# A change to a kernel

A Trainium2 kernel in raw Bass. Each change is traced through the code before it is run; then its result is given, and at the end why.

## The inputs

The reference program's inputs, by name, type and shape:

~~~text
x: float32 [16, 128, 256]
ctx_2048: float32 [16, 128, 256]
L0_attn_Wq: float32 [256, 256]
L0_attn_bq: float32 [256]
L0_attn_Wk: float32 [64, 256]
L0_attn_bk: float32 [64]
L0_attn_Wv: float32 [64, 256]
L0_attn_bv: float32 [64]
L0_attn_Wo: float32 [256, 256]
L0_attn_bo: float32 [256]
L0_attn_q_gain: float32 [16]
L0_xattn_time_decay: float32 [256]
L0_xattn_time_first: float32 [256]
L0_ffn_up_weight: float32 [1024, 256]
L0_ffn_down_weight: float32 [256, 1024]
L0_ffn_up_scale: float32 [1024]
L0_ffn_down_scale: float32 [256]
L0_ffn_output_scale: float32 [1]
~~~

## The kernel

This version passes the check below. Parts that the changes do not touch are left out, as marked.

~~~python
from contextlib import ExitStack
import numpy as np
import concourse.bass as bass
from concourse import mybir
ALU = mybir.AluOpType
ACT = mybir.ActivationFunctionType
F32 = mybir.dt.float32
F16 = mybir.dt.float16
BF16 = mybir.dt.bfloat16
I32 = mybir.dt.int32
AX_X = mybir.AxisListType.X
B, S, D = 16, 128, 256
H, KVH = 16, 4
HD = D // H
KVD = KVH * HD
NQK = H + KVH
DFF = 1024
T = 2
PAIRS = B // T
NC = D // 128
NJ = DFF // 128
E = D + 2 * KVD
REP = H // KVH
VW = 32
MASKED = -1e30
BLOCKS = NQK // 2
QBLOCKS = H // 2
RMS_EPS = 1.1920929e-07
LN_EPS = 1e-5
LN_MAX = float(D) ** 0.5
DEPTH = 4
PEELED = DEPTH + 1
def first(p):
    return isinstance(p, int) and p == 0
def active(p):
    return not isinstance(p, int) or 0 <= p < PAIRS
def build(nc, x, xT, ctxT, wqkv, bqkv, gains, wo, bo, decay_in, first_in, up, down, up_s, down_s, out_s,
          rope_cos, rope_sin, ident_in, out):
    with ExitStack() as ctx:
        def sb(name, shape, dt=F32):
            return ctx.enter_context(nc.sbuf_tensor(name, shape, dt))
        def sem(name):
            return ctx.enter_context(nc.semaphore(name))
        bank = [ctx.enter_context(nc.psum_tensor(f"bank{n}", [128, 512], F32)) for n in range(8)]
        ring = [bank[6], bank[7]]
        wqkv_sb = sb("wqkv_sb", [128, NC, E])
        wo_sb = sb("wo_sb", [128, NC, D])
        bqk_b = sb("bqk_b", [128, E])
        gain_in = sb("gain_in", [128, T, H])
        gain_b = sb("gain_b", [128, T, NQK])
        bo_b = sb("bo_b", [128, D])
        dsc_b = sb("dsc_b", [128, D])
        osc_b = sb("osc_b", [128, 1])
        cos_sb = sb("cos_sb", [128, HD])
        sin_sb = sb("sin_sb", [128, HD])
        id_f = sb("id_f", [128, 128])
        id_h = sb("id_h", [128, 128], F16)
        id_b = sb("id_b", [128, 128], BF16)
        mask_f = sb("mask_f", [128, REP, S])
        mask_sb = sb("mask_sb", [128, REP, S], BF16)
        up_f = sb("up_f", [128, NC, DFF])
        up_sb = sb("up_sb", [128, NC, DFF], F16)
        dn_f = sb("dn_f", [128, NJ, D])
        dn_sb = sb("dn_sb", [128, NJ, D], BF16)
        ups_sb = sb("ups_sb", [128, NJ])
        ups_pow = sb("ups_pow", [128, NJ])
        ups_man = sb("ups_man", [128, NJ])
        tdec = sb("tdec", [128, NC])
        tdec2 = sb("tdec2", [128, NC])
        tfirst = sb("tfirst", [128, NC])
        e_state = sb("e_state", [128, NC])
# ... lines 72 to 82 left out
        v_new = sb("v_new", [128, T, KVH, HD])
        v_sb = sb("v_sb", [128, T, KVH, VW])
        sq = sb("sq", [128, T * NQK, HD])
        ssum = sb("ssum", [128, T * NQK])
        msq = sb("msq", [128, T * NQK])
        lnms = sb("lnms", [128, T * NQK])
        y0 = sb("y0", [128, T * NQK])
        ysq = sb("ysq", [128, T * NQK])
        vy = sb("vy", [128, T * NQK])
        ny0 = sb("ny0", [128, T * NQK])
        rscale = sb("rscale", [128, T * NQK])
        rope_a = sb("rope_a", [128, T * NQK, HD])
        rope_b = sb("rope_b", [128, T * NQK, HD])
        rot = sb("rot", [128, T * NQK, HD])
        qn = sb("qn", [128, T * NQK, HD])
        stack = sb("stack", [128, T, NQK, 4, HD], F16)
        qT_sb = sb("qT_sb", [128, T, QBLOCKS, 128], F16)
        kT_sb = sb("kT_sb", [128, T, 2, 128], F16)
        probs = sb("probs", [128, KVH, REP, 128])
        prec = sb("prec", [128, T, H])
        att_un = sb("att_un", [128, T, REP, S])
        att = sb("att", [128, T, H, HD])
        attT_sb = sb("attT_sb", [128, NC, T, 128])
        r1 = sb("r1", [128, T, D])
        x1 = sb("x1", [128, T, D])
        stats = [sb(f"stats{n}", [128, T, 6]) for n in range(3)]
        mv = [sb(f"mv{n}", [128, T, 2]) for n in range(3)]
        veps = [sb(f"veps{n}", [128, T]) for n in range(3)]
        rstd = [sb(f"rstd{n}", [128, T]) for n in range(3)]
        ke = sb("ke", [128, 2, NC, T, S])
        state = sb("state", [128, 2 * NC * T * S + 2])
# ... lines 114 to 122 left out
        x2_keep = sb("x2_keep", [128, T, D])
        x2hi = sb("x2hi", [128, NC, T, S], F16)
        x2lo = sb("x2lo", [128, NC, T, S], F16)
        hid = sb("hid", [128, NJ, T * S])
        hid_hi = sb("hid_hi", [128, NJ, T * S], F16)
        hid_lo = sb("hid_lo", [128, NJ, T * S], F16)
        o3 = sb("o3", [128, T, D])
        r3 = sb("r3", [128, T, D])
        outb = sb("outb", [128, T, D])
        names = dict(
            xT_in=16, x_in=16, ctx_in=16, stored=16,
            qkv_mm=2, kT_tr=1, qT_tr=2, scores_mm=8, pv_mm=8, attT_tr=1, wo_mm=1, x1T_tr=1, zT_tr=1,
            x2T_tr=1, un_out=2, un_tr=2, up_mm=4, dn_mm=2,
            qk_out=1, v_out=1, sq_done=1, ssum_done=1, msq_done=1, rscale_done=1, rope_done=3, v_ready=1, ln_rms=1, y0_done=1, ysq_done=1, vy_done=1, ny0_done=1,
            rot_done=1, qn_done=1, hi_done=1, lo_done=1, stack_done=3, kT_out=1, q0_out=1, q1_out=1,
            probs_done=8, prec_done=2, att_done=2, attT_out=1, xb_done=1, r1_done=1, bn1=2, ag1=2, ve1=1,
            rs1=1, x1_done=2, ek_done=2, kv_done=1, now_done=2, scan_done=1, fix_done=1, ratio_done=2,
            ln_done=1, rec0_done=1, guess_done=2, ny_done=1, z_done=1, bn2=2, ag2=2, ve2=1,
            rs2=1, x2_done=2, kept=16, x2hi_done=1, x2lo_done=1, hid_done=8, hidhi_done=4, hidlo_first=2, hidlo_done=2,
            o3_done=1, r3_done=1, bn3=2, ag3=2, ve3=1, rs3=1, out_done=2)
        sems = {n: sem(n) for n in names}
        project_in = sem("project_in")
        norm_in = sem("norm_in")
        params_in = sem("params_in")
        ffn_in = sem("ffn_in")
        signs_done = sem("signs_done")
        consts_done = sem("consts_done")
        setup_dve = sem("setup_dve")
        setup_act = sem("setup_act")
        def done(eng, name, p, k=None):
            eng.wait_ge(sems[name], p * names[name] + (names[name] if k is None else k))
        def freed(eng, name, p, back=1, k=None):
            if not (isinstance(p, int) and p < back):
                done(eng, name, p - back, k)
        def alone(eng):
            eng.nop(nofuse=True)
        project_consts = [(wqkv_sb[:], wqkv), (bqk_b[:], bqkv.partition_broadcast(128))]
        norm_consts = [(cos_sb[:], rope_cos), (sin_sb[:], rope_sin),
                       (gain_in[:, 0, :], gains.partition_broadcast(128)),
                       (gain_in[:, 1, :], gains.partition_broadcast(128))]
        consts = [(id_f[:], ident_in), (wo_sb[:], wo), (tdec[:], decay_in), (tfirst[:], first_in), (ups_sb[:], up_s),
                  (bo_b[:], bo.partition_broadcast(128)),
                  (dsc_b[:], down_s.partition_broadcast(128)), (osc_b[:], out_s.partition_broadcast(128))]
        PROJECT_IN = 16 * len(project_consts)
        NORM_IN = 16 * len(norm_consts)
        PARAMS = 16 * len(consts)
        MIXER_IN = 2
        block = ctx.enter_context(nc.Block())
        def pipeline(eng, step, last_extra=0):
            for i in range(PEELED):
                step(i)
            with eng.Fori(PEELED, PAIRS) as i:
                step(i)
            for i in range(PAIRS, PAIRS + DEPTH):
                step(i)
        @block.sync
        def _(sp):
            sp.dma_start(xT_sb[:], xT[0]).then_inc(sems["xT_in"], 16)
            for dst, src in project_consts:
# ... lines 182 to 190 left out
            def step(i):
                if active(i - 2) and (not isinstance(i, int) or i - 1 < PAIRS):
                    done(sp, "kv_done", i - 2)
                    sp.dma_start(ctxT_sb[:], ctxT[i - 1]).then_inc(sems["ctx_in"], 16)
                if not isinstance(i, int) or i + 1 < PAIRS:
                    done(sp, "qkv_mm", i)
                    sp.dma_start(xT_sb[:], xT[i + 1]).then_inc(sems["xT_in"], 16)
                if active(i - 3):
                    done(sp, "x2_done", i - 3)
                    freed(sp, "r3_done", i - 3)
                    sp.dma_start(x2_keep[:], x2[:]).then_inc(sems["kept"], 16)
                if active(i - 4):
                    done(sp, "out_done", i - 4)
                    sp.dma_start(out[i - 4], outb[:]).then_inc(sems["stored"], 16)
                if not isinstance(i, int) or 1 <= i < PAIRS:
                    done(sp, "xb_done", i - 1)
                    sp.dma_start(x_sb[:], x[i]).then_inc(sems["x_in"], 16)
# ... lines 208 to 215 left out
        def _(pe):
            pe.wait_ge(project_in, PROJECT_IN)
            def heads_to_rows(p):
                done(pe, "stack_done", p)
                freed(pe, "attT_out", p)
                for t in range(T):
                    for b in range(2):
                        mm = nc.tensor.transpose(bank[4].bitcast(F16)[:, (2 * t + b) * 128:(2 * t + b + 1) * 128],
                                                 stack[:, t, H + 2 * b:H + 2 * b + 2, :, :].rearrange("p h r d -> p (h r d)"),
                                                 id_h[:])
                mm.then_inc(sems["kT_tr"], 1)
                for t in (1, 0):
                    freed(pe, "hid_done", p, 3, k=6 + 2 * t)
                    for b in range(QBLOCKS):
                        mm = nc.tensor.transpose(bank[3 * t].bitcast(F16)[:, b * 128:(b + 1) * 128],
                                                 stack[:, t, 2 * b:2 * b + 2, :, :].rearrange("p h r d -> p (h r d)"),
                                                 id_h[:])
                    mm.then_inc(sems["qT_tr"], 1)
            def scores(p, n):
                t, g = n // KVH, n % KVH
                if n == 0:
                    done(pe, "kT_out", p)
                if g == 0:
                    done(pe, f"q{t}_out", p)
                if n >= 2:
                    done(pe, "probs_done", p, n - 1)
                else:
                    freed(pe, "probs_done", p, k=T * KVH - 1 + n)
                r = 64 * (g % 2)
                nc.tensor.matmul(ring[n % 2][:], kT_sb[r:r + 64, t, g // 2, :],
                                 qT_sb[r:r + 64, t, 4 * (g // 2):4 * (g // 2) + 4, :].rearrange("p a b -> p (a b)"),
                                 start=True, stop=False)
                nc.tensor.matmul(ring[n % 2][:], id_b[:], mask_sb[:].rearrange("p j s -> p (j s)"),
                                 start=False, stop=True).then_inc(sems["scores_mm"], 1)
            def products(p, n):
                t, g = n // KVH, n % KVH
                if n == 0:
                    done(pe, "v_ready", p)
                    freed(pe, "x2lo_done", p, 2)
                elif n == KVH:
                    freed(pe, "r1_done", p)
                done(pe, "probs_done", p, n + 1)
                r = VW * g
                nc.tensor.matmul(bank[4 - 2 * t][r:r + VW, :], v_sb[:, t, g, :],
                                 probs[:, g].rearrange("p j s -> p (j s)"),
                                 start=True, stop=True).then_inc(sems["pv_mm"], 1)
            def attention_to_tokens(p, t):
                done(pe, "un_out", p, t + 1)
                for j in range(REP):
                    mm = nc.tensor.transpose(bank[4 - 2 * t][:, j * 128:(j + 1) * 128], att_un[:, t, j, :], id_f[:])
                mm.then_inc(sems["un_tr"], 1)
            def project(p):
                done(pe, "xT_in", p)
                for t in range(T):
                    if not first(p):
                        done(pe, f"q{t}_out", p - 1)
                    for c in range(NC):
                        mm = nc.tensor.matmul(bank[3 * t][:, 0:E], xT_sb[:, c, t, :], wqkv_sb[:, c, :],
                                              start=(c == 0), stop=(c == NC - 1))
                    mm.then_inc(sems["qkv_mm"], 1)
            def attention_to_channels(p):
                done(pe, "att_done", p)
                a = att[:].rearrange("p t h d -> p t (h d)")
                for c in range(NC):
                    for t in range(T):
                        mm = nc.tensor.transpose(bank[4][:, (2 * c + t) * 128:(2 * c + t + 1) * 128],
                                                 a[:, t, c * 128:(c + 1) * 128], id_f[:])
                mm.then_inc(sems["attT_tr"], 1)
            def project_out(p):
                done(pe, "attT_out", p)
                for t in range(T):
                    for c in range(NC):
                        mm = nc.tensor.matmul(bank[2][:, t * D:(t + 1) * D], attT_sb[:, c, t, :], wo_sb[:, c, :],
                                              start=(c == 0), stop=(c == NC - 1))
                mm.then_inc(sems["wo_mm"], 1)
            def mixed_to_tokens(p):
                done(pe, "z_done", p)
                for t in range(T):
                    for c in range(NC):
                        mm = nc.tensor.transpose(bank[5][:, t * D + c * 128:t * D + (c + 1) * 128], zT[:, c, t, :], id_f[:])
                mm.then_inc(sems["zT_tr"], 1)
            def ffn_up(p, i, n):
                if n == 0:
                    done(pe, "x2hi_done", p)
                    done(pe, "x2lo_done", p)
                if n >= 2:
                    done(pe, "hid_done", p, 2 * (n - 1))
                elif active(i):
                    done(pe, "v_out", i)
                elif active(i - 1):
                    done(pe, f"q{n}_out", i - 1)
                else:
                    freed(pe, "hid_done", p, k=2 * (n + 3))
                for s in range(2):
                    j = 2 * n + s
                    m = 0
                    for c in range(NC):
                        for part in (x2hi, x2lo):
                            mm = nc.tensor.matmul(bank[3 * (n % 2)][:, s * T * S:(s + 1) * T * S],
                                                  up_sb[:, c, j * 128:(j + 1) * 128],
                                                  part[:, c, :, :].rearrange("p t s -> p (t s)"),
                                                  start=(m == 0), stop=(m == 2 * NC - 1))
                            m += 1
                mm.then_inc(sems["up_mm"], 1)
            def x1_to_channels(p):
                done(pe, "x1_done", p)
                freed(pe, "x2_done", p)
                for c in range(NC):
                    for t in range(T):
                        mm = nc.tensor.transpose(bank[5][:, (2 * c + t) * 128:(2 * c + t + 1) * 128],
                                                 x1[:, t, c * 128:(c + 1) * 128], id_f[:])
                mm.then_inc(sems["x1T_tr"], 1)
            def x2_to_channels(p, i):
                done(pe, "x2_done", p)
# ... lines 330 to 335 left out
                for c in range(NC):
                    for t in range(T):
                        mm = nc.tensor.transpose(bank[4][:, (2 * c + t) * 128:(2 * c + t + 1) * 128],
                                                 x2[:, t, c * 128:(c + 1) * 128], id_f[:])
                mm.then_inc(sems["x2T_tr"], 1)
            def ffn_down(p, t):
                if t == 0:
                    freed(pe, "o3_done", p)
                for j in range(NJ):
                    if t == 0 and j % 2 == 0:
                        done(pe, "hidhi_done", p, j // 2 + 1)
                        if j < NJ // 2:
                            done(pe, "hidlo_first", p, j // 2 + 1)
                        else:
                            done(pe, "hidlo_done", p, j // 2 - 1)
                    for m, part in enumerate((hid_hi, hid_lo)):
                        mm = nc.tensor.matmul(bank[1][:, t * D:(t + 1) * D], part[:, j, t * S:(t + 1) * S],
                                              dn_sb[:, j, :], start=(j == 0 and m == 0),
                                              stop=(j == NJ - 1 and m == 1))
                mm.then_inc(sems["dn_mm"], 1)
            def step(i):
                if isinstance(i, int) and i == 1:
                    pe.wait_ge(params_in, PARAMS)
                    pe.wait_ge(consts_done, 8)
                if isinstance(i, int) and i == 3:
                    pe.wait_ge(signs_done, 1 + NJ)
                if active(i - 1):
                    heads_to_rows(i - 1)
                if active(i - 4):
                    ffn_down(i - 4, 0)
                if active(i - 3):
                    x2_to_channels(i - 3, i)
                if active(i - 4):
                    ffn_down(i - 4, 1)
                if active(i - 2):
                    x1_to_channels(i - 2)
                if active(i - 1):
                    scores(i - 1, 0)
                    scores(i - 1, 1)
                if active(i):
                    project(i)
                if active(i - 1):
                    for n in range(4):
                        scores(i - 1, n + 2)
                        products(i - 1, n)
                if active(i - 3):
                    ffn_up(i - 3, i, 0)
                if active(i - 1):
                    scores(i - 1, 6)
                    products(i - 1, 4)
                    attention_to_tokens(i - 1, 0)
                    scores(i - 1, 7)
                    products(i - 1, 5)
                if active(i - 3):
                    ffn_up(i - 3, i, 1)
                if active(i - 1):
                    products(i - 1, 6)
                    products(i - 1, 7)
                if active(i - 3):
                    ffn_up(i - 3, i, 2)
                if active(i - 1):
                    attention_to_tokens(i - 1, 1)
                if active(i - 3):
                    ffn_up(i - 3, i, 3)
                if active(i - 1):
                    attention_to_channels(i - 1)
                if active(i - 2):
                    mixed_to_tokens(i - 2)
                if active(i - 1):
                    project_out(i - 1)
            pipeline(pe, step)
        @block.scalar
        def _(act):
            nc.scalar.preload_act_table_set("natural_log_exp_and_others")
            def mixer_constants():
                act.wait_ge(params_in, PARAMS)
                nc.scalar.activation(tdec2[:], tdec[:], ACT.Exp).then_inc(setup_act, 1)
                act.wait_ge(setup_act, 1)
                nc.scalar.activation(tdec[:], tdec2[:], ACT.Exp, scale=-1.0).then_inc(setup_act, 1)
                act.wait_ge(setup_dve, MIXER_IN + 2)
                nc.scalar.activation(e_state[:], u_pos[:], ACT.Exp, scale=-1.0).then_inc(setup_act, 1)
                nc.scalar.activation(e_now[:], u_neg[:], ACT.Exp).then_inc(setup_act, 1)
            def signs():
                act.wait_ge(ffn_in, 32)
                nc.scalar.activation(up_sb[:], up_f[:], ACT.Sign).then_inc(signs_done, 1)
                nc.scalar.activation(dn_f[:], dn_f[:], ACT.Sign).then_inc(setup_act, 1)
            def to_rows(p):
                done(act, "kT_tr", p)
                freed(act, "scores_mm", p)
                nc.scalar.activation(kT_sb[:], bank[4].bitcast(F16)[:, 0:512].rearrange("p (t b s) -> p t b s", t=T, b=2),
                                     ACT.Copy).then_inc(sems["kT_out"], 1)
                done(act, "qT_tr", p)
                nc.scalar.activation(qT_sb[:, 0], bank[0].bitcast(F16)[:].rearrange("p (b s) -> p b s", b=QBLOCKS),
                                     ACT.Copy).then_inc(sems["q0_out"], 1)
            def exps(p, *ns):
                for n in ns:
                    done(act, "scores_mm", p, n + 1)
                    if n >= KVH:
                        done(act, "pv_mm", p, n - KVH + 1)
                    else:
                        freed(act, "pv_mm", p, k=n + KVH + 1)
                    nc.scalar.activation(probs[:, n % KVH].rearrange("p a b -> p (a b)"), ring[n % 2][:], ACT.Exp)\
                        .then_inc(sems["probs_done"], 1)
            def take_products(p, t):
                done(act, "pv_mm", p, KVH * (t + 1))
                freed(act, "un_tr", p, k=t + 1)
                nc.scalar.activation(att_un[:, t].rearrange("p j s -> p (j s)"), bank[4 - 2 * t][:], ACT.Copy)\
                    .then_inc(sems["un_out"], 1)
            def reciprocal_guess(p):
                done(act, "ratio_done", p)
                nc.scalar.activation(lnden[:], ratio[:, 1], ACT.Ln).then_inc(sems["ln_done"], 1)
                done(act, "ln_done", p)
                freed(act, "guess_done", p)
                nc.scalar.activation(rec0[:], lnden[:], ACT.Exp, scale=-1.0).then_inc(sems["rec0_done"], 1)
            def relu(p, n):
                if n == 0:
                    freed(act, "hidlo_first", p)
                    freed(act, "hidlo_done", p)
                    freed(act, "dn_mm", p)
                done(act, "up_mm", p, n + 1)
                for j in (2 * n, 2 * n + 1):
                    nc.scalar.activation(hid[:, j, :], bank[3 * (n % 2)][:, (j % 2) * T * S:(j % 2 + 1) * T * S],
                                         ACT.Relu, scale=ups_man[:, j:j + 1]).then_inc(sems["hid_done"], 1)
            def high_bits(p, n):
                done(act, "hid_done", p, 2 * n + 2)
                nc.scalar.activation(hid_hi[:, 2 * n:2 * n + 2], hid[:, 2 * n:2 * n + 2], ACT.Copy)\
                    .then_inc(sems["hidhi_done"], 1)
            def step(i):
# ... lines 464 to 511 left out
                    high_bits(i - 3, 1)
                if active(i - 1):
                    done(act, "attT_tr", i - 1)
                    freed(act, "wo_mm", i - 1)
                    nc.scalar.activation(attT_sb[:].rearrange("p c t s -> p (c t s)"), bank[4][:], ACT.Copy)\
                        .then_inc(sems["attT_out"], 1)
                if active(i - 3):
                    relu(i - 3, 3)
                if active(i):
                    if active(i - 1):
                        done(act, "pv_mm", i - 1)
                    else:
                        act.wait_ge(consts_done, 8)
                    done(act, "v_out", i)
                    nc.scalar.activation(v_sb[:, :, :, 0:HD], v_new[:], ACT.Copy).then_inc(sems["v_ready"], 1)
                if active(i - 3):
                    high_bits(i - 3, 2)
                    high_bits(i - 3, 3)
                if isinstance(i, int) and i == 0:
                    mixer_constants()
                if isinstance(i, int) and i == 1:
                    signs()
            pipeline(act, step)
        @block.gpsimd
        def _(pool):
            nc.gpsimd.memset(half_neg[:], -0.5).then_inc(consts_done, 1)
            nc.gpsimd.memset(ln_max[:], -LN_MAX).then_inc(consts_done, 1)
            nc.gpsimd.memset(v_sb[:], 1.0).then_inc(consts_done, 1)
            pool.wait_ge(params_in, PARAMS)
            nc.gpsimd.tensor_copy(id_h[:], id_f[:]).then_inc(consts_done, 1)
            nc.gpsimd.tensor_copy(id_b[:], id_f[:]).then_inc(consts_done, 1)
            nc.gpsimd.memset(mask_f[:], 0.0).then_inc(consts_done, 1)
            pool.wait_ge(consts_done, 6)
            nc.gpsimd.affine_select(out=mask_f[:], in_=mask_f[:], compare_op=ALU.is_ge, fill=pool.to_reg(MASKED),
                                    base=0, pattern=[[0, REP], [1, S]], channel_multiplier=-1).then_inc(consts_done, 1)
            pool.wait_ge(consts_done, 7)
            nc.gpsimd.tensor_copy(mask_sb[:], mask_f[:]).then_inc(consts_done, 1)
            pool.wait_ge(consts_done, 8)
            def inverse_root(n, p):
                done(pool, f"ag{n + 1}", p)
                alone(pool)
                nc.gpsimd.tensor_scalar(veps[n][:], mv[n][:, :, 1], LN_EPS, 1.0, ALU.add, ALU.mult)\
                    .then_inc(sems[f"ve{n + 1}"], 1)
                done(pool, f"ve{n + 1}", p)
                nc.gpsimd.tensor_tensor(rstd[n][:], veps[n][:], half_neg[:, 0:T], ALU.pow)\
                    .then_inc(sems[f"rs{n + 1}"], 1)
            def rope_products(p):
                if first(p):
                    pool.wait_ge(norm_in, NORM_IN)
                done(pool, "qk_out", p)
                freed(pool, "qn_done", p)
                half = HD // 2
                c = cos_sb[:].unsqueeze(1).to_broadcast([128, T * NQK, HD])
                nc.gpsimd.tensor_tensor(rope_a[:], qk[:], c, ALU.mult).then_inc(sems["rope_done"], 1)
                for to, of in ((0, half), (half, 0)):
                    s = sin_sb[:, to:to + half].unsqueeze(1).to_broadcast([128, T * NQK, half])
                    nc.gpsimd.tensor_tensor(rope_b[:, :, to:to + half], qk[:, :, of:of + half], s, ALU.mult)\
                        .then_inc(sems["rope_done"], 1)
            def step(i):
                if active(i - 2):
                    inverse_root(0, i - 2)
                    p = i - 2
                    if isinstance(i, int) and i == 2:
                        pool.wait_ge(setup_act, 4)
                    done(pool, "ctx_in", p)
                    done(pool, "ek_done", p)
                    nc.gpsimd.tensor_tensor(ke[:, 0], ke[:, 1], ctxT_sb[:], ALU.mult).then_inc(sems["kv_done"], 1)
                    done(pool, "kv_done", p)
                    freed(pool, "ratio_done", p)
                    for c in range(NC):
                        alone(pool)
                        nc.gpsimd.tensor_scalar(now[:, :, c].rearrange("p a t s -> p a (t s)"),
                                                ke[:, :, c].rearrange("p a t s -> p a (t s)"),
                                                e_now[:, c:c + 1], 1.0, ALU.mult, ALU.mult).then_inc(sems["now_done"], 1)
                if active(i - 4):
                    inverse_root(2, i - 4)
                if active(i):
                    rope_products(i)
                    done(pool, "rope_done", i)
                    nc.gpsimd.tensor_tensor(rot[:], rope_a[:], rope_b[:], ALU.add).then_inc(sems["rot_done"], 1)
                if active(i - 2):
                    done(pool, "rec0_done", i - 2)
                    freed(pool, "ny_done", i - 2)
                    nc.gpsimd.tensor_tensor(newt[:], ratio[:, 1], rec0[:], ALU.mult).then_inc(sems["guess_done"], 1)
                    nc.gpsimd.tensor_tensor(guess[:], ratio[:, 0], rec0[:], ALU.mult).then_inc(sems["guess_done"], 1)
                if active(i - 1):
                    done(pool, "x_in", i - 1)
                    freed(pool, "r1_done", i - 1)
                    nc.gpsimd.tensor_tensor(xb_sb[:], x_sb[:], bo_b[:].unsqueeze(1).to_broadcast([128, T, D]), ALU.add)\
                        .then_inc(sems["xb_done"], 1)
                if active(i - 3):
                    p = i - 3
                    for n in (0, 1):
                        done(pool, "hidhi_done", p, n + 1)
                        nc.gpsimd.tensor_tensor(hid_lo[:, 2 * n:2 * n + 2], hid[:, 2 * n:2 * n + 2],
                                                hid_hi[:, 2 * n:2 * n + 2], ALU.subtract)\
                            .then_inc(sems["hidlo_first"], 1)
                if active(i - 2):
                    inverse_root(1, i - 2)
            pipeline(pool, step)
        @block.vector
        def _(dve):
            dve.wait_ge(project_in, PROJECT_IN)
            def gains_constants():
                nc.vector.memset(gain_b[:], -0.5).then_inc(setup_dve, 1)
                dve.wait_ge(norm_in, NORM_IN)
                dve.wait_ge(setup_dve, 1)
                nc.vector.tensor_scalar(gain_b[:, :, 0:H], gain_in[:], -0.5 * HD ** -0.5, None, ALU.mult)\
                    .then_inc(setup_dve, 1)
                dve.wait_ge(setup_dve, 2)
            def mixer_constants():
                dve.wait_ge(params_in, PARAMS)
                nc.vector.tensor_scalar(u_pos[:], tfirst[:], 0.0, None, ALU.max).then_inc(setup_dve, 1)
                nc.vector.tensor_scalar(u_neg[:], tfirst[:], 0.0, None, ALU.min).then_inc(setup_dve, 1)
                nc.vector.memset(dec_sb[:], 1.0).then_inc(setup_dve, 1)
                nc.vector.memset(state[:], 0.0).then_inc(setup_dve, 1)
                nc.vector.tensor_scalar(ups_pow[:].bitcast(I32), ups_sb[:].bitcast(I32), 0x7F800000, None,
                                        ALU.bitwise_and).then_inc(setup_dve, 1)
                nc.vector.tensor_scalar(ups_man[:].bitcast(I32), ups_sb[:].bitcast(I32), -0x7F800001, 0x3F800000,
                                        ALU.bitwise_and, ALU.bitwise_or).then_inc(setup_dve, 1)
                nc.vector.tensor_scalar(dsc_b[:], dsc_b[:], osc_b[:, 0:1], None, ALU.mult).then_inc(setup_dve, 1)
                dve.wait_ge(setup_act, 2)
                dve.wait_ge(setup_dve, MIXER_IN + 7)
                for c in range(NC):
                    nc.vector.tensor_scalar(dec_sb[:, :, c].rearrange("p a t s -> p a (t s)"),
                                            dec_sb[:, :, c].rearrange("p a t s -> p a (t s)"),
                                            tdec[:, c:c + 1], None, ALU.mult).then_inc(setup_dve, 1)
                dve.wait_ge(setup_dve, MIXER_IN + 9)
                nc.vector.memset(dec_sb[:].rearrange("p a c t s -> p (a c t) s")[:, :, 0:1], 0.0).then_inc(setup_dve, 1)
                dve.wait_ge(setup_dve, MIXER_IN + 10)
            def attend_norm(p, t):
                done(dve, "un_tr", p, t + 1)
                o = bank[4 - 2 * t][:].rearrange("p (j g d) -> p j g d", j=REP, g=KVH)
                nc.vector.reciprocal(prec[:, t].rearrange("p (j g) -> p j g", j=REP), o[:, :, :, HD])\
                    .then_inc(sems["prec_done"], 1)
                done(dve, "prec_done", p, t + 1)
                freed(dve, "attT_tr", p)
                nc.vector.tensor_tensor(att[:, t].rearrange("p (g j) d -> p j g d", g=KVH), o[:, :, :, 0:HD],
                                        prec[:, t].rearrange("p (j g) -> p j g", j=REP).unsqueeze(3)
                                        .to_broadcast([128, REP, KVH, HD]), ALU.mult).then_inc(sems["att_done"], 1)
            def moments(n, p, rows):
                for t in range(T):
                    nc.vector.bn_stats(stats[n][:, t], rows[:, t, :]).then_inc(sems[f"bn{n + 1}"], 1)
                for t in range(T):
                    done(dve, f"bn{n + 1}", p, t + 1)
                    alone(dve)
                    nc.vector.bn_aggr(mv[n][:, t], stats[n][:, t]).then_inc(sems[f"ag{n + 1}"], 1)
            def normed(n, p, rows, to, name):
                done(dve, f"rs{n + 1}", p)
                for t in range(T):
                    nc.vector.tensor_scalar(to[:, t], rows[:, t, :], mv[n][:, t, 0:1], rstd[n][:, t:t + 1],
                                            ALU.subtract, ALU.mult).then_inc(sems[name], 1)
            W = NC * T * S
            def scan(p):
                done(dve, "now_done", p)
                nc.vector.tensor_tensor_scan(state[:, 1:2 * W + 1], dec_sb[:].rearrange("p a c t s -> p (a c t s)"),
                                             ke[:].rearrange("p a c t s -> p (a c t s)"), 0.0, ALU.mult, ALU.add)\
                    .then_inc(sems["scan_done"], 1)
            def mix(p):
                done(dve, "scan_done", p)
                nc.vector.tensor_copy(state[:, 0:2 * W].rearrange("p (n s) -> p n s", s=S)[:, :, 0:1],
                                      ke[:].rearrange("p a c t s -> p (a c t) s")[:, :, 0:1]).then_inc(sems["fix_done"], 1)
                done(dve, "fix_done", p)
                for c in range(NC):
                    nc.vector.scalar_tensor_tensor(
                        ratio[:, :, c].rearrange("p a t s -> p a (t s)"),
                        state[:, 0:2 * W].rearrange("p (a c n) -> p a c n", a=2, c=NC)[:, :, c, :],
                        e_state[:, c:c + 1], now[:, :, c].rearrange("p a t s -> p a (t s)"),
                        ALU.mult, ALU.add).then_inc(sems["ratio_done"], 1)
            def down_weights():
                dve.wait_ge(setup_act, 5)
                for j in range(NJ):
                    nc.vector.tensor_scalar(dn_sb[:, j], dn_f[:, j], ups_pow[:, j:j + 1], None, ALU.mult)\
                        .then_inc(signs_done, 1)
            def newton_rms(p):
                done(dve, "y0_done", p)
                nc.vector.tensor_tensor(ysq[:], y0[:], y0[:], ALU.mult).then_inc(sems["ysq_done"], 1)
                done(dve, "ysq_done", p)
                nc.vector.tensor_tensor(vy[:], ysq[:], msq[:], ALU.mult).then_inc(sems["vy_done"], 1)
                done(dve, "vy_done", p)
                nc.vector.scalar_tensor_tensor(ny0[:], vy[:], 3.0, y0[:], ALU.subtract, ALU.mult)\
                    .then_inc(sems["ny0_done"], 1)
                done(dve, "ny0_done", p)
                nc.vector.tensor_tensor(rscale[:], ny0[:], gain_b[:].rearrange("p t h -> p (t h)"), ALU.mult)\
                    .then_inc(sems["rscale_done"], 1)
            def low_bits(p):
                for n in (2, 3):
                    done(dve, "hidhi_done", p, n + 1)
                    nc.vector.tensor_tensor(hid_lo[:, 2 * n:2 * n + 2], hid[:, 2 * n:2 * n + 2],
                                            hid_hi[:, 2 * n:2 * n + 2], ALU.subtract).then_inc(sems["hidlo_done"], 1)
            def fill_stack(p):
                done(dve, "hi_done", p)
                nc.vector.tensor_tensor(stack[:, :, :, 1, :].rearrange("p t h d -> p (t h) d"), qn[:],
                                        stack[:, :, :, 0, :].rearrange("p t h d -> p (t h) d"), ALU.subtract)\
                    .then_inc(sems["lo_done"], 1)
                done(dve, "lo_done", p)
                nc.vector.tensor_copy(stack[:, :, 0:H, 2:4, :].rearrange("p t h r d -> p t h (r d)"),
                                      stack[:, :, 0:H, 0:2, :].rearrange("p t h r d -> p t h (r d)"))\
                    .then_inc(sems["stack_done"], 1)
                for to, of in ((2, 1), (3, 0)):
                    nc.vector.tensor_copy(stack[:, :, H:NQK, to, :], stack[:, :, H:NQK, of, :])\
                        .then_inc(sems["stack_done"], 1)
            z = bank[5][:].rearrange("p (t d) -> p t d", t=T)
            def step(i):
                if isinstance(i, int) and i == 0:
                    gains_constants()
                if active(i - 2):
# ... lines 719 to 721 left out
                    nc.vector.tensor_tensor(r1[:].rearrange("p t d -> p (t d)"), bank[2][:],
                                            xb_sb[:].rearrange("p t d -> p (t d)"), ALU.add).then_inc(sems["r1_done"], 1)
                    done(dve, "r1_done", p)
                    moments(0, p, r1)
                if active(i - 1):
                    p = i - 1
                    done(dve, "qT_tr", p, 1)
                    freed(dve, "scores_mm", p)
                    nc.vector.tensor_copy(qT_sb[:, 1].rearrange("p b s -> p (b s)"), bank[3].bitcast(F16)[:])\
                        .then_inc(sems["q1_out"], 1)
                if active(i - 2):
                    freed(dve, "x1T_tr", i - 2)
                    normed(0, i - 2, r1, x1, "x1_done")
                if active(i - 3):
                    done(dve, "x2hi_done", i - 3)
                    nc.vector.tensor_tensor(x2lo[:].rearrange("p c t s -> p (c t s)"), bank[4][:],
                                            x2hi[:].rearrange("p c t s -> p (c t s)"), ALU.subtract)\
                        .then_inc(sems["x2lo_done"], 1)
                if active(i - 4):
                    p = i - 4
                    done(dve, "dn_mm", p)
                    freed(dve, "r3_done", p)
                    nc.vector.tensor_tensor(o3[:], bank[1][:].rearrange("p (t d) -> p t d", t=T),
                                            dsc_b[:].unsqueeze(1).to_broadcast([128, T, D]), ALU.mult)\
                        .then_inc(sems["o3_done"], 1)
                    done(dve, "o3_done", p)
                    done(dve, "kept", p)
                    nc.vector.tensor_tensor(r3[:], o3[:], x2_keep[:], ALU.add).then_inc(sems["r3_done"], 1)
                    done(dve, "r3_done", p)
                    moments(2, p, r3)
                if active(i):
                    done(dve, "qkv_mm", i)
                    for t in range(T):
                        ins = nc.vector.tensor_tensor(qk[:, t * NQK:(t + 1) * NQK, :].rearrange("p h d -> p (h d)"),
                                                      bank[3 * t][:, 0:NQK * HD], bqk_b[:, 0:NQK * HD], ALU.add)
                    ins.then_inc(sems["qk_out"], 1)
                    freed(dve, "v_ready", i)
# ... lines 759 to 765 left out
                if active(i):
                    done(dve, "sq_done", i)
                    nc.vector.tensor_reduce(ssum[:], sq[:], AX_X, ALU.add).then_inc(sems["ssum_done"], 1)
                    done(dve, "ssum_done", i)
                    nc.vector.tensor_scalar(msq[:], ssum[:], 1.0 / HD, RMS_EPS, ALU.mult, ALU.add)\
# ... lines 771 to 780 left out
                if active(i):
                    done(dve, "rscale_done", i)
                    done(dve, "rot_done", i)
                    nc.vector.tensor_tensor(qn[:], rot[:], rscale[:].unsqueeze(2).to_broadcast([128, T * NQK, HD]),
                                            ALU.mult).then_inc(sems["qn_done"], 1)
                if active(i - 2):
                    p = i - 2
# ... lines 788 to 815 left out
def kernel(x, ctx_2048, L0_attn_Wq, L0_attn_bq, L0_attn_Wk, L0_attn_bk, L0_attn_Wv, L0_attn_bv, L0_attn_Wo,
# ... lines 817 to 820 left out
    def a(v):
        return np.asarray(v)
# ... lines 823 to 825 left out
    def chunked(w):
        return np.ascontiguousarray(w.reshape(-1, 128, w.shape[1]).transpose(1, 0, 2))
    def to_channels(v):
        return np.ascontiguousarray(a(v).reshape(PAIRS, T, S, NC, 128).transpose(0, 4, 3, 1, 2))
# ... lines 830 to 853 left out
    args = [nc.dram_tensor(f"{n}_dram", v.shape, F32, kind="ExternalInput").ap() for n, v in arrays.items()]
    result = nc.dram_tensor("out_dram", (PAIRS, S, T, D), F32, kind="ExternalOutput").ap()
# ... lines 856 to 860 left out
~~~

## The check

Each version is built for the chip and then run in the instruction-level simulator with its race detector on. The run must end, and the outputs must be finite and agree with the reference within bounds. A version can fail by a data race, a semaphore race, a deadlock, NaN or inf, wrong values, a read of memory that it has not written, or a refusal by the build. The simulator fills memory that was never written with NaN and refuses most reads of bytes that still belong to an earlier tile. The race detector takes semaphore waits and drains, with what follows from them, as order. Queue order serves between TensorE's matmuls and transposes, except in the row-tile case below; on another engine it does not order a compute instruction's write after an earlier compute instruction's read, whatever the distance. It also counts as data races, when nothing orders them, two engines on one PSUM bank and 32-partition quadrant, reads included; two matmuls from different row tiles of one tiling mode into one bank and quadrant; and two Pool instructions in which different Q7 cores both read or both write the same 16 partitions, the cores being counted from each operand's start partition. A wait on an engine's compute instruction covers its earlier compute instructions. Most reads of SBUF or PSUM bytes last written under another tensor's name are refused, padding included.

## Change 1, to the kernel above

~~~diff
--- before.py
+++ after.py
@@ -28,6 +28,7 @@
 RMS_EPS = 1.1920929e-07
 LN_EPS = 1e-5
 LN_MAX = float(D) ** 0.5
+GAIN_LIMIT = 0.0
 DEPTH = 4
 PEELED = DEPTH + 1
 def first(p):
@@ -56,6 +57,9 @@
         id_f = sb("id_f", [128, 128])
         id_h = sb("id_h", [128, 128], F16)
         id_b = sb("id_b", [128, 128], BF16)
+        gain_sq = sb("gain_sq", [128, H])
+        gain_top = sb("gain_top", [128, 1])
+        guard = sb("guard", [128, 1], I32)
         mask_f = sb("mask_f", [128, REP, S])
         mask_sb = sb("mask_sb", [128, REP, S], BF16)
         up_f = sb("up_f", [128, NC, DFF])
@@ -98,6 +102,10 @@
         stack = sb("stack", [128, T, NQK, 4, HD], F16)
         qT_sb = sb("qT_sb", [128, T, QBLOCKS, 128], F16)
         kT_sb = sb("kT_sb", [128, T, 2, 128], F16)
+        maskq_f = sb("maskq_f", [128, REP, S])
+        maskq_sb = sb("maskq_sb", [128, REP, S], BF16)
+        row_max = sb("row_max", [128, T * KVH, REP])
+        shift = sb("shift", [T * H, S])
         probs = sb("probs", [128, KVH, REP, 128])
         prec = sb("prec", [128, T, H])
         att_un = sb("att_un", [128, T, REP, S])
@@ -132,7 +140,7 @@
         names = dict(
             xT_in=16, x_in=16, ctx_in=16, stored=16,
             qkv_mm=2, kT_tr=1, qT_tr=2, scores_mm=8, pv_mm=8, attT_tr=1, wo_mm=1, x1T_tr=1, zT_tr=1,
-            x2T_tr=1, un_out=2, un_tr=2, up_mm=4, dn_mm=2,
+            x2T_tr=1, rows_mm=8, rows_max=8, max_tr=1, shift_done=1, un_out=2, un_tr=2, up_mm=4, dn_mm=2,
             qk_out=1, v_out=1, sq_done=1, ssum_done=1, msq_done=1, rscale_done=1, rope_done=3, v_ready=1, ln_rms=1, y0_done=1, ysq_done=1, vy_done=1, ny0_done=1,
             rot_done=1, qn_done=1, hi_done=1, lo_done=1, stack_done=3, kT_out=1, q0_out=1, q1_out=1,
             probs_done=8, prec_done=2, att_done=2, attT_out=1, xb_done=1, r1_done=1, bn1=2, ag1=2, ve1=1,
@@ -166,7 +174,7 @@
         PROJECT_IN = 16 * len(project_consts)
         NORM_IN = 16 * len(norm_consts)
         PARAMS = 16 * len(consts)
-        MIXER_IN = 2
+        MIXER_IN = 5
         block = ctx.enter_context(nc.Block())
         def pipeline(eng, step, last_extra=0):
             for i in range(PEELED):
@@ -231,7 +239,27 @@
                                                  stack[:, t, 2 * b:2 * b + 2, :, :].rearrange("p h r d -> p (h r d)"),
                                                  id_h[:])
                     mm.then_inc(sems["qT_tr"], 1)
-            def scores(p, n):
+            def row_scores(p):
+                done(pe, "kT_out", p)
+                done(pe, "q0_out", p)
+                done(pe, "q1_out", p)
+                freed(pe, "r1_done", p)
+                for n in range(T * KVH):
+                    t, g = n // KVH, n % KVH
+                    if n >= 1:
+                        done(pe, "rows_max", p, n)
+                    r = 64 * (g % 2)
+                    nc.tensor.matmul(bank[2][:], id_b[:], maskq_sb[:].rearrange("p j s -> p (j s)"),
+                                     start=True, stop=False)
+                    for j in range(REP):
+                        mm = nc.tensor.matmul(bank[2][:, j * S:(j + 1) * S], qT_sb[r:r + 64, t, 4 * (g // 2) + j, :],
+                                              kT_sb[r:r + 64, t, g // 2, :], start=False, stop=(j == REP - 1))
+                    mm.then_inc(sems["rows_mm"], 1)
+                done(pe, "rows_max", p)
+                nc.tensor.transpose(bank[2][0:T * H, 0:S], row_max[:].rearrange("p n j -> p (n j)"), id_f[:])\
+                    .then_inc(sems["max_tr"], 1)
+                done(pe, "shift_done", p)
+            def scores(p, n, guarded):
                 t, g = n // KVH, n % KVH
                 if n == 0:
                     done(pe, "kT_out", p)
@@ -245,8 +273,15 @@
                 nc.tensor.matmul(ring[n % 2][:], kT_sb[r:r + 64, t, g // 2, :],
                                  qT_sb[r:r + 64, t, 4 * (g // 2):4 * (g // 2) + 4, :].rearrange("p a b -> p (a b)"),
                                  start=True, stop=False)
-                nc.tensor.matmul(ring[n % 2][:], id_b[:], mask_sb[:].rearrange("p j s -> p (j s)"),
-                                 start=False, stop=True).then_inc(sems["scores_mm"], 1)
+                mm = nc.tensor.matmul(ring[n % 2][:], id_b[:], mask_sb[:].rearrange("p j s -> p (j s)"),
+                                      start=False, stop=not guarded)
+                if guarded:
+                    for j in range(REP):
+                        h = n * REP + j
+                        mm = nc.tensor.matmul(ring[n % 2][:, j * S:(j + 1) * S],
+                                              id_f[0:T * H, h:h + 1].to_broadcast([T * H, S]), shift[:],
+                                              start=False, stop=(j == REP - 1))
+                mm.then_inc(sems["scores_mm"], 1)
             def products(p, n):
                 t, g = n // KVH, n % KVH
                 if n == 0:
@@ -353,10 +388,42 @@
                                               dn_sb[:, j, :], start=(j == 0 and m == 0),
                                               stop=(j == NJ - 1 and m == 1))
                 mm.then_inc(sems["dn_mm"], 1)
+            guard_flag = []
+            def attend(i, guarded):
+                if active(i - 1):
+                    scores(i - 1, 0, guarded)
+                    scores(i - 1, 1, guarded)
+                if active(i):
+                    project(i)
+                if active(i - 1):
+                    for n in range(4):
+                        scores(i - 1, n + 2, guarded)
+                        products(i - 1, n)
+                if active(i - 3):
+                    ffn_up(i - 3, i, 0)
+                if active(i - 1):
+                    scores(i - 1, 6, guarded)
+                    products(i - 1, 4)
+                    attention_to_tokens(i - 1, 0)
+                    scores(i - 1, 7, guarded)
+                    products(i - 1, 5)
+                if active(i - 3):
+                    ffn_up(i - 3, i, 1)
+                if active(i - 1):
+                    products(i - 1, 6)
+                    products(i - 1, 7)
+                if active(i - 3):
+                    ffn_up(i - 3, i, 2)
+                if active(i - 1):
+                    attention_to_tokens(i - 1, 1)
+                if active(i - 3):
+                    ffn_up(i - 3, i, 3)
             def step(i):
                 if isinstance(i, int) and i == 1:
                     pe.wait_ge(params_in, PARAMS)
-                    pe.wait_ge(consts_done, 8)
+                    pe.wait_ge(consts_done, 11)
+                    pe.wait_ge(setup_dve, MIXER_IN)
+                    guard_flag.append(pe.value_load(guard[0:1, 0:1], min_val=0, max_val=1))
                 if isinstance(i, int) and i == 3:
                     pe.wait_ge(signs_done, 1 + NJ)
                 if active(i - 1):
@@ -369,34 +436,14 @@
                     ffn_down(i - 4, 1)
                 if active(i - 2):
                     x1_to_channels(i - 2)
-                if active(i - 1):
-                    scores(i - 1, 0)
-                    scores(i - 1, 1)
-                if active(i):
-                    project(i)
-                if active(i - 1):
-                    for n in range(4):
-                        scores(i - 1, n + 2)
-                        products(i - 1, n)
-                if active(i - 3):
-                    ffn_up(i - 3, i, 0)
-                if active(i - 1):
-                    scores(i - 1, 6)
-                    products(i - 1, 4)
-                    attention_to_tokens(i - 1, 0)
-                    scores(i - 1, 7)
-                    products(i - 1, 5)
-                if active(i - 3):
-                    ffn_up(i - 3, i, 1)
-                if active(i - 1):
-                    products(i - 1, 6)
-                    products(i - 1, 7)
-                if active(i - 3):
-                    ffn_up(i - 3, i, 2)
-                if active(i - 1):
-                    attention_to_tokens(i - 1, 1)
-                if active(i - 3):
-                    ffn_up(i - 3, i, 3)
+                if not active(i - 1):
+                    attend(i, False)
+                else:
+                    with pe.If(guard_flag[0]):
+                        row_scores(i - 1)
+                        attend(i, True)
+                    with pe.Else():
+                        attend(i, False)
                 if active(i - 1):
                     attention_to_channels(i - 1)
                 if active(i - 2):
@@ -521,7 +568,7 @@
                     if active(i - 1):
                         done(act, "pv_mm", i - 1)
                     else:
-                        act.wait_ge(consts_done, 8)
+                        act.wait_ge(consts_done, 11)
                     done(act, "v_out", i)
                     nc.scalar.activation(v_sb[:, :, :, 0:HD], v_new[:], ACT.Copy).then_inc(sems["v_ready"], 1)
                 if active(i - 3):
@@ -541,12 +588,16 @@
             nc.gpsimd.tensor_copy(id_h[:], id_f[:]).then_inc(consts_done, 1)
             nc.gpsimd.tensor_copy(id_b[:], id_f[:]).then_inc(consts_done, 1)
             nc.gpsimd.memset(mask_f[:], 0.0).then_inc(consts_done, 1)
-            pool.wait_ge(consts_done, 6)
+            nc.gpsimd.memset(maskq_f[:], 0.0).then_inc(consts_done, 1)
+            pool.wait_ge(consts_done, 7)
             nc.gpsimd.affine_select(out=mask_f[:], in_=mask_f[:], compare_op=ALU.is_ge, fill=pool.to_reg(MASKED),
                                     base=0, pattern=[[0, REP], [1, S]], channel_multiplier=-1).then_inc(consts_done, 1)
-            pool.wait_ge(consts_done, 7)
+            nc.gpsimd.affine_select(out=maskq_f[:], in_=maskq_f[:], compare_op=ALU.is_ge, fill=pool.to_reg(MASKED),
+                                    base=0, pattern=[[0, REP], [-1, S]], channel_multiplier=1).then_inc(consts_done, 1)
+            pool.wait_ge(consts_done, 9)
             nc.gpsimd.tensor_copy(mask_sb[:], mask_f[:]).then_inc(consts_done, 1)
-            pool.wait_ge(consts_done, 8)
+            nc.gpsimd.tensor_copy(maskq_sb[:], maskq_f[:]).then_inc(consts_done, 1)
+            pool.wait_ge(consts_done, 11)
             def inverse_root(n, p):
                 done(pool, f"ag{n + 1}", p)
                 alone(pool)
@@ -618,7 +669,24 @@
                 dve.wait_ge(setup_dve, 1)
                 nc.vector.tensor_scalar(gain_b[:, :, 0:H], gain_in[:], -0.5 * HD ** -0.5, None, ALU.mult)\
                     .then_inc(setup_dve, 1)
-                dve.wait_ge(setup_dve, 2)
+                nc.vector.tensor_tensor(gain_sq[:], gain_in[:, 0], gain_in[:, 0], ALU.mult).then_inc(setup_dve, 1)
+                dve.wait_ge(setup_dve, 3)
+                nc.vector.tensor_reduce(gain_top[:], gain_sq[:], AX_X, ALU.max).then_inc(setup_dve, 1)
+                dve.wait_ge(setup_dve, 4)
+                nc.vector.tensor_scalar(guard[:], gain_top[:], GAIN_LIMIT * GAIN_LIMIT, None, ALU.is_gt)\
+                    .then_inc(setup_dve, 1)
+                dve.wait_ge(setup_dve, 5)
+                guard_flag.append(dve.value_load(guard[0:1, 0:1], min_val=0, max_val=1))
+            guard_flag = []
+            def row_maxima(p):
+                for n in range(T * KVH):
+                    done(dve, "rows_mm", p, n + 1)
+                    nc.vector.tensor_reduce(row_max[:, n], bank[2][:].rearrange("p (j s) -> p j s", j=REP), AX_X,
+                                            ALU.max).then_inc(sems["rows_max"], 1)
+                done(dve, "max_tr", p)
+                freed(dve, "scores_mm", p)
+                nc.vector.tensor_scalar(shift[:], bank[2][0:T * H, 0:S], -1.0, None, ALU.mult)\
+                    .then_inc(sems["shift_done"], 1)
             def mixer_constants():
                 dve.wait_ge(params_in, PARAMS)
                 nc.vector.tensor_scalar(u_pos[:], tfirst[:], 0.0, None, ALU.max).then_inc(setup_dve, 1)
@@ -737,6 +805,9 @@
                     nc.vector.tensor_tensor(x2lo[:].rearrange("p c t s -> p (c t s)"), bank[4][:],
                                             x2hi[:].rearrange("p c t s -> p (c t s)"), ALU.subtract)\
                         .then_inc(sems["x2lo_done"], 1)
+                if active(i - 1):
+                    with dve.If(guard_flag[0]):
+                        row_maxima(i - 1)
                 if active(i - 4):
                     p = i - 4
                     done(dve, "dn_mm", p)
~~~

### Trace

1. Diff in order.
   - `GAIN_LIMIT = 0.0` is added.
   - SBUF `gain_sq`, `gain_top`, `guard` (I32), `maskq_f`, `maskq_sb`, `row_max` [128,8,4] and `shift` [32,128] are added.
   - Semaphores `rows_mm=8`, `rows_max=8`, `max_tr=1`, `shift_done=1` are added, and `MIXER_IN` goes from 2 to 5.
   - PE gains `row_scores` on bank 2, a `guarded` argument to `scores`, `attend`, a `value_load`, and an If/Else.
   - The PE and ACT waits on `consts_done` go from 8 to 11.
   - Pool builds a second mask.
   - DVE computes `guard` and gains `row_maxima` under an If.

2. Which branch runs? `guard` is `gain_top > 0`, the maximum squared gain. Any nonzero gain gives 1, so the guarded path runs for every p from 0 to 63. Both engines read the same word, so PE and DVE agree.

3. Setup counts. DVE increments `setup_dve` at `gain_b` memset (1), scale (2), `gain_sq` (3), `gain_top` (4), `guard` (5). The waits 3, 4, 5 sit before the reduce, the compare and the `value_load`. PE waits for `MIXER_IN` = 5 before its load. The later `MIXER_IN + 2, 7, 9, 10` shift by the same 3, and no other engine increments this semaphore. `gain_in` arrives under `norm_in`. The counts agree.

4. Pool counts: three memsets (3), `id_h`, `id_b` (5), `mask_f`, `maskq_f` (7), two `affine_select` (9), two copies (11). Waits at 7, 9 and 11 separate each stage, and PE's wait for 11 covers `maskq_sb`. The new mask keeps q − s ≥ 0, with queries on partitions and keys on the free axis, which is the transpose of the old one. Every operand starts at partition 0, so each core keeps its own 16 partitions.

5. Values of `row_scores`. The stationary operand is `qT_sb[r:r + 64, t, 4 * (g // 2) + j, :]` and the moving one `kT_sb[r:r + 64, t, g // 2, :]`. These are the same blocks that `scores` pairs, with roles exchanged, so out[q,k] holds the same products. The identity matmul with `start=True` covers all 512 columns, and the four slices then accumulate. The Trainium skill's page on PSUM says such a first matmul clears the bits of the bank and later ones add where set, so no slice loses the mask. Key 0 is allowed for every query, hence each maximum is finite.

6. Values of `shift`. `row_max` flattens to n*4+j, and the transpose gives [32,128] in bank 2: 32 partitions, 512 bytes. DVE negates it. For h = n*4+j, `id_f[0:32, h:h+1]` broadcast to 128 columns selects row h, so −max[h,q] is added to every key partition. Exponents are then at most about 0, the ones column sums to about 1 or more, and the normalisation cancels the shift. Masked entries remain near −1e30 and give 0. Is the group spoiled? The first matmul alone has `start=True`; the mask and shift matmuls add. Values hold.

7. Are bank 2's old users finished? For p=0 nothing precedes. For p=7, `freed(pe, "r1_done", p)` waits for r1 of p=6, whose DVE read follows `wo_mm`. The earlier ACT and DVE reads of that bank precede `project_out`: PE waited for `un_out` and `att_done` of p=6. So the first row matmul is ordered.

8. Inside bank 2: n=0 is written, `rows_mm` reaches 8p+1, DVE reduces, `rows_max` reaches 8p+1, and only then does n=1 write. After n=7 PE waits for 8p+8, transposes, increments `max_tr`, then waits `shift_done` after DVE's read. Products 4 to 7 write bank 2 later. There is no interval in which DVE and PE hold it together.

9. Row tiles. In bank 2, n=0 uses r=0 and n=1 uses r=64, the same 64-row mode. Could they meet? The `rows_max` wait for n stands between them and follows completion of the earlier group. In the rings, bank 6 always has r=0 and bank 7 r=64, because n and n+2 share parity. The new 32-row matmuls all use row 0, so within that mode no second row tile exists.

10. SBUF reuse. `row_max` for p+1 is written after DVE itself waited for `max_tr` of p. `shift` is written after `freed(dve, "scores_mm", p)`; `scores_mm` is now attached to the last shift matmul, so all eight groups of p−1 have read it. `kT_sb` and `qT_sb` writers wait for the same semaphore, and `row_scores` comes earlier on PE, so it is covered. On p=0 nothing is pending.

11. Deadlock, step i=5, p=4. PE does `heads_to_rows(4)`, `ffn_down(1,0)`, `x2_to_channels(2)`, `ffn_down(1,1)`, `x1_to_channels(3)`, then `row_scores(4)`. DVE before `row_maxima(4)` does r1(3), moments, q1(4), x1(3) and x2lo(2). r1 and x1 need `wo_mm` of the previous step and Pool's `inverse_root(0)`, which opens Pool's step. q1 needs `qT_tr`. x1 is ready before PE's `x1_to_channels` demands it. `dn_mm` is consumed after `row_maxima`, but `ffn_down` precedes `row_scores` and does not wait for that o3; it waits for o3(0). `qkv_mm` comes after on both engines.

12. One edge needs ACT: x2lo waits for `x2hi_done`. If ACT placed x2hi after `exps(i-1, 0)`, then row maxima, shift and scores would form a cycle. ACT's order is in the omitted lines 464 to 511, and the inner waits of `x2_to_channels` are also left out. This cannot be decided from the text. `kT_out` and `q0_out` were already required before the first scores, so they cannot sit behind exps.

13. Trip ends. At i=0 `attend(0, False)` performs only `project(0)`. At i=1 the load precedes the first If. In the Fori body both branches are traced with the register i. At i=64, p=63 is still guarded; at i=65 `active(64)` is false on PE and DVE alike, and unguarded `attend` still issues `ffn_up`. Semaphore totals per p stay equal.

14. Legality. PE writes PSUM only; DVE reads one PSUM input and writes SBUF; the new Pool operations touch SBUF only. `maskq_sb` is BF16 against `id_b` BF16, and the shift pair is F32. The zero-step stationary operand remains on partitions 0 to 31 through dim 0. The Trainium skill does not say whether a zero step is refused there, nor how the builder treats the If on one engine. Growth is under 4 KiB; printed tiles come to little over half of the usable space, so it is not decisive.

15. Weighing. No printed line gives a certain fault. The riskiest new access is the reuse of bank 2 by the row scores, closed by `freed(pe, "r1_done", p)`, `done(pe, "rows_max", p, n)` and `done(pe, "shift_done", p)`. Remaining doubts are the unseen ACT order (deadlock) and a build refusal. The forecast is a pass.

Verdict before the run: it passes the check (chance of passing: 77 in 100).

### Result

The version passed the check.

## Why change 1 passed

A near version read memory that it had not written, or went out of bounds:

~~~text
RuntimeError: Attempt to read data for sbuf tensor maskq_sb (id: 65) accessed memory that's uninitialized
~~~

From that version to this one:

~~~diff
--- before.py
+++ after.py
@@ -422,5 +422,5 @@
                 if isinstance(i, int) and i == 1:
                     pe.wait_ge(params_in, PARAMS)
-                    pe.wait_ge(consts_done, 10)
+                    pe.wait_ge(consts_done, 11)
                     pe.wait_ge(setup_dve, MIXER_IN)
                     guard_flag.append(pe.value_load(guard[0:1, 0:1], min_val=0, max_val=1))
@@ -569,5 +569,5 @@
                         done(act, "pv_mm", i - 1)
                     else:
-                        act.wait_ge(consts_done, 10)
+                        act.wait_ge(consts_done, 11)
                     done(act, "v_out", i)
                     nc.scalar.activation(v_sb[:, :, :, 0:HD], v_new[:], ACT.Copy).then_inc(sems["v_ready"], 1)
@@ -597,5 +597,6 @@
             pool.wait_ge(consts_done, 9)
             nc.gpsimd.tensor_copy(mask_sb[:], mask_f[:]).then_inc(consts_done, 1)
-            pool.wait_ge(consts_done, 10)
+            nc.gpsimd.tensor_copy(maskq_sb[:], maskq_f[:]).then_inc(consts_done, 1)
+            pool.wait_ge(consts_done, 11)
             def inverse_root(n, p):
                 done(pool, f"ag{n + 1}", p)
~~~

The easiest place to break is the second mask. `row_scores` opens every group with a matmul of `id_b[:]` against `maskq_sb[:]`, a new buffer with exactly one writer: `nc.gpsimd.tensor_copy(maskq_sb[:], maskq_f[:])`. The near version lacks that copy, and its run stopped on an uninitialized read of `maskq_sb`. Its last wait value of 10 matched its own ten increments, so the waits were satisfiable and simply covered no write of that buffer.

Here the increments are three memsets, two identity copies, two mask memsets, two selects and two mask copies, 11 in all. PE waits for all 11 before its first `row_scores`, so the write is both present and ordered. A version with the copy but a PE wait of 10 is not run. By the code, that wait could be met before the second copy had finished.

Bank 2 is the other risk. `freed(pe, "r1_done", p)` keeps the row scores behind the previous pair's residual read. `done(pe, "rows_max", p, n)` separates the eight groups, and `done(pe, "shift_done", p)` holds PE until the transposed maxima have been read.

The deciding rule, that for most reads the bytes must first be written under their own name, comes from the check and the message.

The trace in hindsight. The forecast was right. Step 4 decided it: it counted 11 increments and found that PE's wait for 11 "covers maskq_sb", the very buffer the near version left unwritten. Steps 7 and 8 closed bank 2.

Steps 2 and 13 give false numbers. `B, S, D = 16, 128, 256`, `T = 2` and `PAIRS = B // T` make 8 pairs, so p runs from 0 to 7, not to 63. The last guarded step is i=8 with p=7, and `active(i - 1)` is false from i=9, not from i=65. The argument of step 13 holds with these values, so the forecast is not affected.

Step 12 left the order of ACT's work in omitted lines open; the pass settles that no deadlock arose in the simulator. The left-out waits of `x2_to_channels` are settled to the same extent. Step 7's "follows `wo_mm`" on DVE also rested on left-out lines. Step 14's doubts about a zero step and the If are settled for this build and simulation, not for the chip. Step 2 depended on gains that are not printed; the near version's message, raised on a buffer read only in `row_scores`, shows that the guarded branch ran there.

To carry over. When a change adds a second constant beside an existing one, find the instruction that writes the new buffer, recount the setup increments, and check that the reader's wait includes that write. A wait that matches the count proves nothing about a buffer no instruction writes.
